# A change to a kernel

A Trainium2 kernel in raw Bass. Each change is traced through the code before it is run; then its result is given, and at the end why.

## The inputs

From the reference program:

~~~python
kernel_name = 'mk_perceiver_d2_seqx_r4_2e2080'
~~~

The reference program's inputs, by name, type and shape:

~~~text
x: float32 [1, 256, 512]
ctx_2048: float32 [1, 4096, 512]
L0_xattn_Wq: float32 [512, 512]
L0_xattn_Wk: float32 [512, 512]
L0_xattn_Wv: float32 [512, 512]
L0_attn_Wq: float32 [512, 512]
L0_attn_bq: float32 [512]
L0_attn_Bq: float32 [16, 512]
L0_attn_Aq: float32 [512, 16]
L0_attn_Wk: float32 [512, 512]
L0_attn_bk: float32 [512]
L0_attn_Bk: float32 [16, 512]
L0_attn_Ak: float32 [512, 16]
L0_attn_Wv: float32 [512, 512]
L0_attn_bv: float32 [512]
L0_attn_Bv: float32 [16, 512]
L0_attn_Av: float32 [512, 16]
L0_attn_Wo: float32 [512, 512]
L0_attn_bo: float32 [512]
L0_attn_Bo: float32 [16, 512]
L0_attn_Ao: float32 [512, 16]
L0_ffn_gate_w: float32 [16, 512]
L0_ffn_w_gate: float32 [16, 512, 352]
L0_ffn_w_up: float32 [16, 512, 352]
L0_ffn_w_down: float32 [16, 352, 512]
L0_ffn_ws_gate: float32 [512, 704]
L0_ffn_ws_up: float32 [512, 704]
L0_ffn_ws_down: float32 [704, 512]
L1_xattn_wq: float32 [512, 512]
L1_xattn_bq: float32 [512]
L1_xattn_wkv: float32 [1024, 512]
L1_xattn_bkv: float32 [1024]
L1_xattn_wp: float32 [512, 512]
L1_xattn_bp: float32 [512]
L1_attn_wq: float32 [512, 512]
L1_attn_wk: float32 [512, 128]
L1_attn_wv: float32 [512, 128]
L1_attn_wo: float32 [512, 512]
L1_ffn_wg: float32 [32, 512]
L1_ffn_w1: float32 [32, 512, 192]
L1_ffn_v1: float32 [32, 512, 192]
L1_ffn_w2: float32 [32, 192, 512]
~~~

## The kernel

This version passes the check below. Parts that the changes do not touch are left out, as marked.

~~~python
from contextlib import ExitStack
import concourse.bass as bass
import numpy as np
from concourse import mybir
F32 = mybir.dt.float32
F32R = mybir.dt.float32r
F16 = mybir.dt.float16
BF16 = mybir.dt.bfloat16
I32 = mybir.dt.int32
ALU = mybir.AluOpType
ACT = mybir.ActivationFunctionType
AX = mybir.AxisListType.X
P = 128
D = 512
NC = D // P
L = 256
NT = L // P
M = 4096
MT = M // P
LN_EPS = 1e-5
ROUND = 12582912.0
class Shared:
    pass
def stage_setup(nc, ctx, A):
    g = Shared()
    g.x = ctx.enter_context(nc.sbuf_tensor("x_res", [P, NT, D], F32))
    g.xn = ctx.enter_context(nc.sbuf_tensor("x_norm", [P, NT, D], F32))
    g.xnT = ctx.enter_context(nc.sbuf_tensor("x_norm_T", [P, NC, L], F32))
    g.ident = ctx.enter_context(nc.sbuf_tensor("ident", [P, P], F32))
    g.ident16 = ctx.enter_context(nc.sbuf_tensor("ident16", [P, P], F16))
# ... lines 31 to 37 stand in the diff
    loaded = ctx.enter_context(nc.semaphore("x_loaded"))
    cleared = ctx.enter_context(nc.semaphore("ident_cleared"))
    made = ctx.enter_context(nc.semaphore("ident_made"))
    with nc.semaphore("first_of_stages") as first:
        g.stage_semaphores = range(first.num, 256)
    with nc.Block() as block:
        @block.sync
        def _(sp):
            sp.dma_start(g.x[:, :, :], A["x"]).then_inc(loaded, 16)
            sp.wait_ge(loaded, 16)
        @block.gpsimd
        def _(pool):
            pool.memset(g.ident[:, :], 0.0).then_inc(cleared, 1)
            pool.memset(g.ones[:, :], 1.0)
            pool.memset(g.neg_half[:, :], -0.5)
            pool.memset(g.zeros[:, :], 0.0)
# ... lines 54 to 59 left out
def stage_layernorm(nc, g, tag, prefetch):
    with ExitStack() as ctx:
# ... lines 62 to 67 left out
        with nc.Block() as block:
# ... lines 69 to 74 left out
            def _(dve):
# ... lines 76 to 81 left out
                dve.tensor_scalar(veps[:, :], mv[:, :, 1], LN_EPS, None, ALU.add).then_inc(g.var_ready, 1)
# ... lines 83 to 105 left out
def stage_finish(nc, ctx, g, out):
    stored = ctx.enter_context(nc.semaphore("out_stored"))
# ... lines 108 to 112 left out
XH = 32
XHD = D // XH
XP = XH // 2
XG = XH // 4
RMS_EPS = 1e-6
class WeightSplit:
    def __init__(self, nc, ctx, tag, src, raw, hi, lo):
        self.src, self.raw, self.hi, self.lo = src, raw, hi, lo
        self.loaded = [ctx.enter_context(nc.semaphore(f"{tag}loaded{c}")) for c in range(NC)]
        self.rounded = ctx.enter_context(nc.semaphore(tag + "rounded"))
    def load(self, sp):
        for c in range(NC):
            sp.dma_start(self.raw[:, c, :], self.src[:, c, :]).then_inc(self.loaded[c], 16)
    def round(self, act, c):
        act.wait_ge(self.loaded[c], 16)
        act.activation(self.hi[:, c, :], self.raw[:, c, :], ACT.Copy).then_inc(self.rounded, 1)
    def rest(self, eng, c):
        eng.wait_ge(self.rounded, c + 1)
        return eng.tensor_tensor(self.lo[:, c, :], self.raw[:, c, :], self.hi[:, c, :].bitcast(F32), ALU.subtract)
def product3(pe, out, a, b, start, stop):
    pe.matmul(out, a[0], b[0], start=start, stop=False, skip_group_check=True)
    pe.matmul(out, a[1], b[0], start=False, stop=False, skip_group_check=True)
    return pe.matmul(out, a[0], b[1], start=False, stop=stop, skip_group_check=True)
RSQRT_STEPS = 10
def rsqrt(dve, y, x, t, done, count):
    dve.tensor_scalar(y.bitcast(I32), x.bitcast(I32), -0.5, 1597463007.0, ALU.mult, ALU.add).then_inc(done, 1)
    for i in range(3):
        dve.wait_ge(done, count + 3 * i + 1)
        dve.tensor_tensor(t, y, y, ALU.mult).then_inc(done, 1)
        dve.wait_ge(done, count + 3 * i + 2)
        dve.scalar_tensor_tensor(out=t, in0=t, scalar=-0.5, in1=x, op0=ALU.mult, op1=ALU.mult).then_inc(done, 1)
        dve.wait_ge(done, count + 3 * i + 3)
        dve.scalar_tensor_tensor(out=y, in0=t, scalar=1.5, in1=y, op0=ALU.add, op1=ALU.mult).then_inc(done, 1)
    dve.wait_ge(done, count + RSQRT_STEPS)
def heads_of(a, d):
    return a.rearrange("p (h d) -> p h d", d=d)
def stage_cross0(nc, g, A):
    with ExitStack() as ctx:
        def sb(name, shape, dt):
# ... lines 152 to 366 stand in the diff
                    dve.tensor_tensor(k_stack[:, :, 2, :], k3, k_stack[:, :, 0, :],
# ... lines 368 to 449 stand in the diff
                dve.tensor_tensor(g.x[:, :, :], g.x[:, :, :], o[:, :, :], ALU.add)
def attention_core(nc, g, tag, pairs, scale, q_of, k_of, pv_of, mask, outT):
    LAG, TAKE_LAG, S_BANKS, SLOTS = 4, 2, 4, 5
    items = pairs * NT
    with ExitStack() as ctx:
        def sb(name, shape, dt):
            return ctx.enter_context(nc.sbuf_tensor(tag + name, shape, dt))
        def sem(name):
            return ctx.enter_context(nc.semaphore(tag + name))
        masked = sb("masked", [P, SLOTS, 2, L], F32) if mask is not None else None
        probs = sb("probs", [P, SLOTS, 2, L], F32)
        probsT = sb("probsT", [P, 2, NT, 2, L], F32)
        peak = sb("peak", [P, items, 2], F32)
        shift = sb("shift", [P, items, 2], F32)
        total = sb("total", [P, items, 2], F32)
        inverse = sb("inverse", [P, items, 2], F32)
        (scores_ready, masked_ready, peak_ready, shift_ready, exps_ready, inverse_ready, probs_a_ready, probs_b_ready, turned,
         probsT_ready, pv_done) = (sem(n) for n in ("scores_ready", "masked_ready", "peak_ready", "shift_ready",
                                                    "exps_ready", "inverse_ready", "probs_a_ready", "probs_b_ready", "turned",
                                                    "probsT_ready", "pv_done"))
        with nc.Block() as block:
            @block.tensor
            def _(pe):
                def turn(i):
# ... lines 474 to 482 left out
                    last.then_inc(turned, 1)
                def values(p):
                    pe.wait_ge(probsT_ready, NT * p + NT)
                    for v, a, kt, o, start in pv_of(p):
                        last = pe.matmul(o, v, probsT[:, p % 2, kt, a, :], start=start, stop=True,
                                         skip_group_check=True)
                    last.then_inc(pv_done, 1)
                for i in range(items + LAG + 1):
                    if i < items:
                        if i >= S_BANKS:
                            pe.wait_ge(exps_ready, 2 * (i - S_BANKS) + 2)
                        pe.matmul(g.bank[i % S_BANKS][:, :], q_of(i // 2, i % 2), k_of(i // 2),
                                  start=True, stop=True).then_inc(scores_ready, 1)
# ... lines 496 to 550 left out
            def _(act):
                def exps(i):
# ... lines 553 to 555 left out
                    for a in range(2):
                        s = (masked[:, i % SLOTS, a, :] if mask is not None
                             else g.bank[i % S_BANKS][:, a * L:(a + 1) * L])
                        act.activation(probs[:, i % SLOTS, a, :], s, ACT.Exp, bias=shift[:, i, a:a + 1],
                                       scale=scale, accum_out=total[:, i, a:a + 1]).then_inc(exps_ready, 1)
# ... lines 561 to 576 left out
def stage_attn0(nc, g, A):
    with ExitStack() as ctx:
        def sb(name, shape, dt):
            return ctx.enter_context(nc.sbuf_tensor("a0_" + name, shape, dt))
        def sem(name):
            return ctx.enter_context(nc.semaphore("a0_" + name))
# ... lines 583 to 591 left out
        w_loaded = [sem("w_loaded_" + n) for n in names]
        down_loaded, up_loaded, low_made, low_cleared, pad_cleared, q_done, k_done, v_done, lowo_made = (
            sem(n) for n in ("down_loaded", "up_loaded", "low_made", "low_cleared", "pad_cleared", "q_done",
                             "k_done", "v_done", "lowo_made"))
        def prefetch(sp):
            sp.dma_start(down[:, :, :, :], A["a0_down"]).then_inc(down_loaded, 16)
            sp.dma_start(up[:, :, :], A["a0_up"]).then_inc(up_loaded, 16)
            for n in (1, 0, 2, 3):
                sp.dma_start(w[n][:, :, :], A["a0_w" + names[n] + "T"]).then_inc(w_loaded[n], 16)
# ... lines 601 to 689 left out
B_H, B_HD, B_KV = 32, 16, 8
def stage_attn1(nc, g, A):
    with ExitStack() as ctx:
        def sb(name, shape, dt):
            return ctx.enter_context(nc.sbuf_tensor("a1_" + name, shape, dt))
        def sem(name):
            return ctx.enter_context(nc.semaphore("a1_" + name))
        wq = sb("wq", [P, NC, D], F32)
        wk = sb("wk", [P, NC, D], F32)
        wv = sb("wv", [P, NC, B_KV * B_HD], F32)
        wo = sb("wo", [P, NC, D], F32)
        rows = sb("rows", [P, 8], F32)
# ... lines 702 to 706 left out
        wq_loaded, wk_loaded, wv_loaded, wo_loaded, rows_loaded, v_cleared, mask_cleared, q_done, k_done, v_done = (
            sem(n) for n in ("wq_loaded", "wk_loaded", "wv_loaded", "wo_loaded", "rows_loaded", "v_cleared",
                             "mask_cleared", "q_done", "k_done", "v_done"))
        def prefetch(sp):
            for dst, name, s in ((wk, "a1_wk", wk_loaded), (wq, "a1_wq", wq_loaded), (wv, "a1_wv", wv_loaded),
                                 (wo, "a1_wo", wo_loaded)):
                sp.dma_start(dst[:, :, :], A[name]).then_inc(s, 16)
            sp.dma_start(rows[:, :], A["rows16"]).then_inc(rows_loaded, 16)
# ... lines 715 to 790 left out
Y_H, Y_HD = 16, 32
# ... lines 792 to 794 left out
    T = range(len(tiles))
# ... lines 796 to 811 left out
def stage_cross1(nc, g, A):
    with ExitStack() as ctx:
        def sb(name, shape, dt, c=ctx):
            return c.enter_context(nc.sbuf_tensor("x1_" + name, shape, dt))
        def sem(name):
            return ctx.enter_context(nc.semaphore("x1_" + name))
        keys_dram = nc.dram_tensor("x1_keys_dram", (MT // 2, 2, P, NC, 2 * P), F32, kind="Internal").ap()
        wpT = sb("wpT", [P, NC, D], F32)
        q_stack = sb("q_stack", [P, Y_H, L], F32R)
        bias = sb("bias", [P, 2, NC], F32)
        vals = sb("vals", [P, MT, D], F32)
# ... lines 823 to 828 left out
        ctx_raw = sb("ctx_raw", [P, 2, NC, 2 * P], F32, pass_scope)
        ctx_loaded = [sem("ctx_loaded0"), sem("ctx_loaded1")]
        w_hi = sb("w_hi", [P, NC, 2 * D], F32R, pass_scope)
        w_lo = sb("w_lo", [P, NC, 2 * D], F32R, pass_scope)
        with ExitStack() as c1:
            wq = sb("wq", [P, NC, D], F32, c1)
# ... lines 835 to 927 left out
        with ExitStack() as c2:
            ctx_hi = sb("ctx_hi", [P, 2, NC, 2 * P], F32R, c2)
            ctx_lo = sb("ctx_lo", [P, 2, NC, 2 * P], F32R, c2)
            keys = sb("keys", [P, 2, NC, 2 * P], F32, c2)
# ... lines 932 to 936 left out
                sem(n) for n in ("ctx_hi_ready", "ctx_split", "unit_done", "unit_taken", "keys_hi_ready",
                                 "scores_ready", "scores_read"))
            CHUNKS, UNITS, STEPS, BANKS = MT // 4, 4, 4, 4
            def turns(eng, body):
                with eng.Fori(0, CHUNKS // 2 - 1) as i:
                    body(2 * i, 0, True, True)
                    body(2 * i + 1, 1, True, True)
                body(CHUNKS - 2, 0, True, False)
                body(CHUNKS - 1, 1, False, False)
# ... lines 946 to 948 left out
                    def load(n, s):
                        sp.dma_start(ctx_raw[:, s, :, :], A["ctxT2"][n]).then_inc(ctx_loaded[s], 16)
# ... lines 951 to 956 left out
                    def turn(i, u):
                        for s in range(2):
                            sp.wait_ge(ctx_split, 2 * i + s + 1)
                            load(2 * i + s + 2, s)
                            store(2 * i + s, s, u)
# ... lines 962 to 982 left out
                    def body(k, u, prep, more):
                        if prep:
                            for s in range(2):
                                low(2 * k + 2 + s, s, 1 - u)
# ... lines 987 to 1082 left out
        k_stack = sb("k_stack", [P, 2, Y_H, 2 * P], F32R)
# ... lines 1084 to 1090 left out
        with nc.sbuf_tensor("x1_peak", [P, NT, Y_H], F32) as peak, nc.sbuf_tensor("x1_peakT", [Y_H, L], F32R) as peakT:
# ... lines 1092 to 1123 left out
        with ExitStack() as c4:
            v_now = sb("v_now", [P, 2, D], F32, c4)
            PE_SUMS = (2, 3)
            RING, LAG, BANKS = Y_PAIRS, 4, 4
            probs = sb("probs", [P, RING, 2 * L], F32, c4)
# ... lines 1129 to 1152 left out
                    def body(T, v, first, prep):
                        if prep:
                            pool.wait_ge(pv_done, 8 * T + RING)
                            fetch(T + 1, 1 - v % 2)
# ... lines 1157 to 1238 left out
            oT = sb("oT", [P, 4, L], F32, c5)
# ... lines 1240 to 1313 left out
def stage_moe(nc, g, A, tag, experts, best, hidden, shared, normalise):
# ... lines 1315 to 1319 left out
    rows = [slice(0, w) for w in widths]
# ... lines 1321 to 1323 left out
    with ExitStack() as ctx:
        def sb(name, shape, dt, c=ctx):
            return c.enter_context(nc.sbuf_tensor(tag + name, shape, dt))
        def sem(name):
            return ctx.enter_context(nc.semaphore(tag + name))
# ... lines 1329 to 1351 left out
        gu_rounded, w_rounded, gu_split, w_split, gu_done, silu_ready, h_ready, h_rounded, h_split, y_done, y_added = (
# ... lines 1353 to 1366 left out
        def prefetch(sp):
            sp.dma_start(gate[:, :, :], A[tag + "gate"]).then_inc(gate_loaded, 16)
            for e in range(2):
                load_up(sp, e, e)
                load_down(sp, e, e)
        stage_layernorm(nc, g, "ln_" + tag, prefetch)
        def turns(eng, body):
            with eng.Fori(0, total // 2 - 1) as i:
                body(2 * i, 0, True, True)
                body(2 * i + 1, 1, True, True)
            body(total - 2, 0, True, False)
            body(total - 1, 1, False, False)
        with nc.Block() as block:
# ... lines 1380 to 1443 left out
                def body(e, u, prep, more):
                    if more:
                        split_down(e + 2, u)
# ... lines 1447 to 1450 left out
            def _(dve):
# ... lines 1452 to 1495 left out
                def add(e, u, t):
# ... lines 1497 to 1525 left out
            def _(pe):
# ... lines 1527 to 1544 left out
                def down(e, u):
                    pe.wait_ge(w_split, e + 1)
# ... lines 1547 to 1562 left out
                def body(e, u, prep, more):
                    if prep:
                        up(e + 1, 1 - u)
                    down(e, u)
# ... lines 1567 to 1571 left out
STAGES = {"x0": stage_cross0, "a0": stage_attn0, "m0": stage_moe0,
          "x1": stage_cross1, "a1": stage_attn1, "m1": stage_moe1}
def perceiver(nc, A, out, stages=tuple(STAGES)):
    with ExitStack() as ctx:
        g = stage_setup(nc, ctx, A)
        for name in stages:
            STAGES[name](nc, g, A)
        stage_finish(nc, ctx, g, out)
def chunked(w):
    return np.ascontiguousarray(w.reshape(-1, P, w.shape[-1]).transpose(1, 0, 2))
def lay_out(inputs):
    a = {k: np.asarray(v) for k, v in inputs.items()}
    ctx_rows = a["ctx_2048"][0]
    out = {
        "x": np.ascontiguousarray(a["x"][0].reshape(NT, P, D).transpose(1, 0, 2)),
        "ctxT": np.ascontiguousarray(ctx_rows.reshape(MT, P, NC, P).transpose(0, 3, 2, 1).reshape(MT, P, D)),
# ... lines 1588 to 1594 stand in the diff
    for n in "qkvo":
        out[f"a0_w{n}T"] = chunked(a[f"L0_attn_W{n}"].T)
    out["a1_wq"] = chunked(a["L1_attn_wq"])
    wk = a["L1_attn_wk"].reshape(D, B_KV, 1, B_HD)
    out["a1_wk"] = chunked(np.broadcast_to(wk, (D, B_KV, B_H // B_KV, B_HD)).reshape(D, D))
    out["a1_wv"] = chunked(a["L1_attn_wv"])
    out["a1_wo"] = chunked(a["L1_attn_wo"])
    out["rows16"] = np.ascontiguousarray(np.repeat(np.eye(8, dtype=np.float32), B_HD, axis=0))
    out["ctxT2"] = np.ascontiguousarray(ctx_rows.reshape(MT // 2, 2 * P, NC, P).transpose(0, 3, 2, 1))
    out["x1_wq"] = chunked(a["L1_xattn_wq"])
    out["x1_wp"] = chunked(a["L1_xattn_wp"])
    out["x1_wkvT"] = chunked(a["L1_xattn_wkv"].T)
    out["x1_bias"] = np.ascontiguousarray(
        np.stack([a["L1_xattn_bq"], a["L1_xattn_bkv"][:D]]).reshape(2, NC, P).transpose(2, 0, 1))
    out["x1_bv"] = np.ascontiguousarray(np.broadcast_to(a["L1_xattn_bkv"][None, D:], (P, D)))
    out["x1_bp"] = np.ascontiguousarray(a["L1_xattn_bp"][None])
    def experts(tag, gate, wg, wu, wd):
        out[tag + "gate"] = chunked(gate.T)
        gu = np.concatenate([wg, wu], axis=2)
        rest = wg.shape[2] % P
# ... lines 1615 to 1619 left out
        return np.stack(np.split(w, 2, axis=axis))
# ... lines 1621 to 1626 left out
def kernel(**inputs):
# ... lines 1628 to 1631 left out
    A = {name[3:]: nc.dram_tensor(name, array.shape, mybir.dt.from_np(array.dtype), kind="ExternalInput").ap()
# ... lines 1633 to 1637 left out
~~~

## The check

Each version is built for the chip and then run in the instruction-level simulator with its race detector on. The run must end, and the outputs must be finite and agree with the reference within bounds. A version can fail by a data race, a semaphore race, a deadlock, NaN or inf, wrong values, a read of memory that it has not written, or a refusal by the build. The simulator fills memory that was never written with NaN and refuses most reads of bytes that still belong to an earlier tile.

## Change 1, to the kernel above

~~~diff
--- before.py
+++ after.py
@@ -31,7 +31,8 @@
     g.ones = ctx.enter_context(nc.sbuf_tensor("ones", [P, P], F32))
     g.zeros = ctx.enter_context(nc.sbuf_tensor("zeros", [P, 512], BF16))
     g.neg_half = ctx.enter_context(nc.sbuf_tensor("neg_half", [P, 64], F32))
-    g.bank = [ctx.enter_context(nc.psum_tensor(f"bank{i}", [P, 512], F32)) for i in range(8)]
+    g.psum = ctx.enter_context(nc.psum_tensor("psum", [P, 8, 512], F32))
+    g.bank = [g.psum[:, i, :] for i in range(8)]
     g.norms = 0
     g.step, g.var_ready, g.rstd_ready, g.normed, g.turned = (
         ctx.enter_context(nc.semaphore("norm_" + n)) for n in ("step", "var_ready", "rstd_ready", "normed", "turned"))
@@ -152,215 +153,275 @@
             return ctx.enter_context(nc.sbuf_tensor("x0_" + name, shape, dt))
         def sem(name):
             return ctx.enter_context(nc.semaphore("x0_" + name))
-        q_pad = sb("q_pad", [P, XP, 2 * L], F16)
+        HH, HP, HG = XH // 2, XH // 4, XH // 8
+        HW = HH * XHD
+        STEPS = 2 * MT
+        SLOTS = 4
+        K_STEPS = RSQRT_STEPS + 2
+        q_rows = sb("q_rows", [P, XP, L], F16)
+        w_raw = sb("w_raw", [P, NC, 2 * D], F32)
         w_hi = sb("w_hi", [P, NC, 2 * D], F32R)
         w_lo = sb("w_lo", [P, NC, 2 * D], F32R)
-        ctx_raw = sb("ctx_raw", [P, 2, NC * P], F32)
-        ctx_loaded = [sem("ctx_loaded0"), sem("ctx_loaded1")]
+        ctx_raw = sb("ctx_raw", [P, SLOTS, NC * P], F32)
+        ctx_loaded = [sem(f"ctx_loaded{n}") for n in range(SLOTS)]
         wq = sb("wq", [P, NC, D], F32)
+        wq_loaded = sem("wq_loaded")
+        w_loaded = [[sem(f"w_loaded{half}{c}") for c in range(NC)] for half in range(2)]
+        def load_context(sp, n, row):
+            sp.dma_start(ctx_raw[:, n, :], A["ctxT"][row]).then_inc(ctx_loaded[n], 16)
+        def prefetch(sp):
+            sp.dma_start(wq[:, :, :], A["x0_wqT"]).then_inc(wq_loaded, 16)
+            load_context(sp, 0, 0)
+            for half in range(2):
+                cols = slice(half * D, (half + 1) * D)
+                for c in range(NC):
+                    sp.dma_start(w_raw[:, c, cols], A["x0_wkvT"][:, c, cols]).then_inc(w_loaded[half][c], 16)
+                for n in range(1, SLOTS):
+                    if half == 0:
+                        load_context(sp, n, n)
+        stage_layernorm(nc, g, "ln_x0_", prefetch)
         q_sq = sb("q_sq", [P, NT, D], F32)
-        q_ss = sb("q_ss", [P, NT, XH], F32)
-        q_rs = sb("q_rs", [P, NT, XH], F32)
-        q_tmp = sb("q_tmp", [P, XH], F32)
+        q_ss = sb("q_ss", [P, NT * XH], F32)
+        q_rs = sb("q_rs", [P, NT * XH], F32)
+        q_tmp = sb("q_tmp", [P, NT * XH], F32)
         qn = sb("qn", [P, NT, D], F32)
         q_stack = sb("q_stack", [P, NT, XH, 4, XHD], F16)
-        kv_raw = sb("kv_raw", [P, NC, 2 * D], F32)
-        kv = WeightSplit(nc, ctx, "x0w_", A["x0_wkvT"], kv_raw, w_hi, w_lo)
-        wq_loaded = sem("wq_loaded")
-        def load_context(sp, n):
-            sp.dma_start(ctx_raw[:, n, :], A["ctxT"][n]).then_inc(ctx_loaded[n], 16)
-        def prefetch(sp):
-            sp.dma_start(wq[:, :, :], A["x0_wqT"]).then_inc(wq_loaded, 16)
-            load_context(sp, 0)
-            kv.load(sp)
-            load_context(sp, 1)
-        stage_layernorm(nc, g, "ln_x0_", prefetch)
-        ctx_hi = sb("ctx_hi", [P, 2, NC * P], F32R)
-        ctx_lo = sb("ctx_lo", [P, 2, NC * P], F32R)
-        sq = sb("sq", [P, D], F32)
-        ss = sb("ss", [P, XH], F32)
-        ms = sb("ms", [P, XH], F32)
-        rs = sb("rs", [P, XH], F32)
-        rs_tmp = sb("rs_tmp", [P, XH], F32)
-        kn = sb("kn", [P, D], F32)
-        k_stack = sb("k_stack", [P, XH, 4, XHD], F16)
-        keysT = sb("keysT", [P, 2, XP, P], F16)
-        vals = sb("vals", [P, 2, XH, XHD + 1], F32)
-        probs = sb("probs", [P, 4, 2 * L], F32)
+        ctx_hi = sb("ctx_hi", [P, SLOTS, NC * P], F32R)
+        ctx_lo = sb("ctx_lo", [P, SLOTS, NC * P], F32R)
+        sq = sb("sq", [P, 2, HW], F32)
+        ss = sb("ss", [P, 2 * HH], F32)
+        ms = sb("ms", [P, 2 * HH], F32)
+        rs = sb("rs", [P, 2 * HH], F32)
+        rs_tmp = sb("rs_tmp", [P, 2 * HH], F32)
+        k_raw = sb("k_raw", [P, SLOTS, HW], F32)
+        kn = sb("kn", [P, HW], F32)
+        k_stack = sb("k_stack", [P, HH, 4, XHD], F16)
+        keysT = sb("keysT", [P, 2, HP, P], F16)
+        vals = sb("vals", [P, 2, HH, XHD + 1], F32)
+        probs = sb("probs", [P, HG, 4 * L], F32)
         oT = sb("oT", [P, XG, L], F32)
         rsum = sb("rsum", [P, NT, XH], F32)
         o = sb("o", [P, NT, D], F32)
-        (q_projected, q_squared, q_step, q_stacked, q_turned, q_placed, pad_cleared, w_split_even, w_split_odd) = (
+        (q_projected, q_squared, q_step, q_stacked, q_turned, q_placed, w_rounded, w_split) = (
             sem(n) for n in ("q_projected", "q_squared", "q_step", "q_stacked", "q_turned", "q_placed",
-                             "pad_cleared", "w_split_even", "w_split_odd"))
-        (ctx_hi_ready, ctx_split, consts_ready, k_projected, v_projected, k_squared, k_step, k_scaled, k_stacked,
-         turned_a, turned_b, keys_a_ready, keys_b_ready, vals_ready, scores_ready, probs_ready, pv_done) = (
+                             "w_rounded", "w_split"))
+        (ctx_hi_ready, ctx_split, consts_ready, k_projected, v_projected, k_squared, k_copied, k_step, k_scaled,
+         k_stacked, turned, keys_ready, vals_ready, scores_ready, probs_ready, pv_done, acc_taken) = (
              sem(n) for n in (
-                 "ctx_hi_ready", "ctx_split", "consts_ready", "k_projected", "v_projected", "k_squared", "k_step",
-                 "k_scaled", "k_stacked", "turned_a", "turned_b", "keys_a_ready", "keys_b_ready", "vals_ready",
-                 "scores_ready", "probs_ready", "pv_done"))
+                 "ctx_hi_ready", "ctx_split", "consts_ready", "k_projected", "v_projected", "k_squared", "k_copied",
+                 "k_step", "k_scaled", "k_stacked", "turned", "keys_ready", "vals_ready", "scores_ready",
+                 "probs_ready", "pv_done", "acc_taken"))
         oT_ready, oT_turned, rsum_ready, o_ready = (sem(n) for n in ("oT_ready", "oT_turned", "rsum_ready",
                                                                     "o_ready"))
-        acc, s_bank, k_bank, v_bank = g.bank[0:4], g.bank[4:6], g.bank[6], g.bank[7]
-        SCORE_BANKS, PROB_GROUPS = 2, 2
-        K_AT = {0: (0, 1), 1: (2,), 2: (3,)}
-        V_AT = {3: (0,), 4: (1,), 5: (2,), 6: (3,)}
-        SQUARE_AFTER, VALUES_AFTER = 5, 13
-        TURN_A, TURN_B = 7, 1
-        K_STEPS = RSQRT_STEPS + 2
+        acc, s_bank, kv_bank, turn_bank = g.bank[0:2], g.bank[2:6], g.bank[6], g.bank[7]
+        k_part, v_part = kv_bank[:, 0:HW], kv_bank[:, HW:2 * HW]
         def turns(eng, body):
-            body(0, 0, True, True, first=True)
-            with eng.Fori(0, MT // 2 - 2) as i:
-                body(2 * i + 1, 1, True, True)
-                body(2 * i + 2, 0, True, True)
-            body(MT - 3, 1, True, True)
-            body(MT - 2, 0, True, False)
-            body(MT - 1, 1, False, False)
+            for half in range(2):
+                at = half * MT
+                body(at, 0, at)
+                with eng.Fori(0, MT // SLOTS - 1) as i:
+                    for u in range(SLOTS):
+                        body(4 * i + at + 1 + u, (1 + u) % SLOTS, at + 1)
+                for n in range(at + MT - 3, at + MT):
+                    body(n, n % SLOTS, n)
+        def half_of(n):
+            return n // MT
         with nc.Block() as block:
             @block.sync
             def _(sp):
-                with sp.Fori(0, MT // 2 - 1) as i:
-                    for u in range(2):
-                        sp.wait_ge(ctx_split, 2 * i + u + 1)
-                        sp.dma_start(ctx_raw[:, u, :], A["ctxT"][2 * i + u + 2]).then_inc(ctx_loaded[u], 16)
+                with sp.Fori(0, MT // SLOTS - 1) as i:
+                    for u in range(SLOTS):
+                        sp.wait_ge(ctx_split, 4 * i + u + 1)
+                        load_context(sp, u, 4 * i + u + SLOTS)
+                with sp.Fori(0, MT // SLOTS) as i:
+                    for u in range(SLOTS):
+                        sp.wait_ge(ctx_split, 4 * i + u + MT - SLOTS + 1)
+                        load_context(sp, u, 4 * i + u)
             @block.gpsimd
             def _(pool):
                 pool.memset(vals[:, :, :, XHD:XHD + 1], 1.0).then_inc(consts_ready, 1)
-                pool.memset(q_pad[:, :, :].rearrange("p a n -> p (a n)").bitcast(F32), 0.0).then_inc(pad_cleared, 1)
-                for c in (1, 3):
-                    kv.rest(pool, c).then_inc(w_split_odd, 1)
             @block.tensor
             def _(pe):
-                def project(n, s, c, half):
-                    if c == 0 and half == 0:
-                        pe.wait_ge(ctx_split, n + 1)
+                def project(s, c, out, at):
                     a = [b[:, s, c * P:(c + 1) * P] for b in (ctx_hi, ctx_lo)]
-                    w = [b[:, c, half * D:(half + 1) * D] for b in (w_hi, w_lo)]
-                    last = product3(pe, (k_bank, v_bank)[half][:, :], a, w, c == 0, c == NC - 1)
-                    if c == NC - 1:
-                        last.then_inc((k_projected, v_projected)[half], 1)
-                def turn(n, half):
-                    if half:
-                        pe.wait_ge(vals_ready, n + 1)
-                    else:
-                        pe.wait_ge(k_stacked, n + 1)
-                    bank = (k_bank, v_bank)[half][:, :].bitcast(F16)
-                    for i in range(XP // 2):
-                        p = half * (XP // 2) + i
-                        last = pe.transpose(bank[:, i * P:(i + 1) * P], k_stack[:, 2 * p:2 * p + 2, :, :].rearrange("p h s d -> p (h s d)"),
+                    w = [b[:, c, at:at + HW] for b in (w_hi, w_lo)]
+                    return product3(pe, out, a, w, c == 0, c == NC - 1)
+                def keys(n, s, half, out):
+                    pe.wait_ge(ctx_split, n + 1)
+                    for c in range(NC):
+                        if isinstance(n, int) and n == 0:
+                            pe.wait_ge(w_split, c + 1)
+                        last = project(s, c, out, half * D)
+                    last.then_inc(k_projected, 1)
+                def values(s, half, out):
+                    for c in range(NC):
+                        last = project(s, c, out, half * D + HW)
+                    last.then_inc(v_projected, 1)
+                def turn(n):
+                    pe.wait_ge(k_stacked, n + 1)
+                    for p in range(HP):
+                        last = pe.transpose(turn_bank.bitcast(F16)[:, p * P:(p + 1) * P],
+                                            k_stack[:, 2 * p:2 * p + 2, :, :].rearrange("p h s d -> p (h s d)"),
                                             g.ident16[:, :])
-                    last.then_inc((turned_a, turned_b)[half], 1)
-                def values(T, u, grp):
-                    pe.wait_ge(probs_ready, 16 * T + 2 * grp + 2 + SCORE_BANKS)
+                    last.then_inc(turned, 1)
+                def score(n, s, half, grp):
+                    pe.wait_ge(probs_ready, 4 * n + grp + 1)
+                    for b in range(2):
+                        for a in range(2):
+                            rows = slice(64 * a, 64 * a + 64)
+                            last = pe.matmul(s_bank[2 * (grp % 2) + a][:, b * L:(b + 1) * L],
+                                             keysT[rows, s % 2, 2 * grp + b, :],
+                                             q_rows[rows, half * HP + 2 * grp + b, :], start=True, stop=True)
+                    last.then_inc(scores_ready, 1)
+                def weigh(n, s, grp):
+                    pe.wait_ge(probs_ready, 4 * n + grp + 1 + 2)
                     for q in range(4):
-                        p, a = 2 * grp + q // 2, q % 2
+                        at = (q % 2) * 2 * L + (q // 2) * L
                         last = pe.matmul(acc[grp // 2][32 * q:32 * q + XHD + 1, (grp % 2) * L:(grp % 2 + 1) * L],
-                                         vals[:, u, 4 * grp + q, :], probs[:, p % 4, a * L:(a + 1) * L],
+                                         vals[:, s % 2, 4 * grp + q, :], probs[:, grp, at:at + L],
                                          start=False, stop=False, skip_group_check=True)
                     last.then_inc(pv_done, 1)
+                def clear():
+                    for b in acc:
+                        pe.matmul(b, g.zeros[:, 0:P], g.zeros[:, :], start=True, stop=False, skip_group_check=True)
                 pe.wait_ge(wq_loaded, 16)
                 for t in range(NT):
                     for c in range(NC):
-                        last = pe.matmul(s_bank[t][:, :], g.xnT[:, c, t * P:(t + 1) * P], wq[:, c, :],
+                        last = pe.matmul(s_bank[t], g.xnT[:, c, t * P:(t + 1) * P], wq[:, c, :],
                                          start=(c == 0), stop=(c == NC - 1))
                     last.then_inc(q_projected, 1)
-                for half in range(2):
-                    for c in range(NC):
-                        if half == 0:
-                            pe.wait_ge((w_split_even, w_split_odd)[c % 2], c // 2 + 1)
-                        project(0, 0, c, half)
-                pe.wait_ge(q_stacked, NT)
+                keys(0, 0, 0, k_part)
+                keys(1, 1, 0, turn_bank[:, 0:HW])
+                values(0, 0, turn_bank[:, HW:2 * HW])
+                pe.wait_ge(k_copied, 1)
+                keys(2, 2, 0, k_part)
+                pe.wait_ge(q_stacked, 1)
                 for p in range(XP):
-                    o16 = acc[p // 4][:, :].bitcast(F16)
+                    o16 = (acc + s_bank[2:4])[p // 4].bitcast(F16)
                     for t in range(NT):
                         last = pe.transpose(o16[:, (p % 4) * L + t * P:(p % 4) * L + (t + 1) * P],
                                             q_stack[:, t, 2 * p:2 * p + 2, :, :].rearrange("p h s d -> p (h s d)"),
                                             g.ident16[:, :])
                     if p % 4 == 3:
                         last.then_inc(q_turned, 1)
-                turn(0, 0)
-                pe.wait_ge(q_placed, 8)
-                for b in acc:
-                    pe.matmul(b[:, :], g.zeros[:, 0:P], g.zeros[:, :], start=True, stop=False,
-                              skip_group_check=True)
+                pe.wait_ge(k_copied, 2)
+                pe.wait_ge(vals_ready, 1)
+                turn(0)
+                pe.wait_ge(q_placed, 4)
+                clear()
                 pe.wait_ge(consts_ready, 1)
-                def body(T, u, prep, split, first=False):
-                    for grp in range(XP // 2):
-                        if grp == 0:
-                            pe.wait_ge(keys_a_ready, T + 1)
-                        if grp == TURN_B:
-                            turn(T, 1)
-                        if grp == 3:
-                            pe.wait_ge(keys_b_ready, T + 1)
-                        for b in range(2):
-                            j = 2 * grp + b
-                            pe.wait_ge(probs_ready, 16 * T + j + 1)
-                            pe.matmul(s_bank[b][:, :], keysT[:, u, j, :], q_pad[:, j, :], start=True,
-                                      stop=True).then_inc(scores_ready, 1)
-                        if prep:
-                            for c in K_AT.get(grp, ()):
-                                project(T + 1, 1 - u, c, 0)
-                            for c in V_AT.get(grp, ()):
-                                project(T + 1, 1 - u, c, 1)
-                            if grp == TURN_A:
-                                turn(T + 1, 0)
-                        if grp >= 1:
-                            values(T, u, grp - 1)
-                        elif not first:
-                            values(T - 1, 1 - u, XP // 2 - 1)
+                def body(n, s, at):
+                    half = half_of(at)
+                    pe.wait_ge(keys_ready, n + 1)
+                    for grp in (0, 1):
+                        score(n, s, half, grp)
+                    if at:
+                        for grp in (2, 3):
+                            weigh(n - 1, (s + 3) % SLOTS, grp)
+                    if at + 3 < STEPS:
+                        pe.wait_ge(k_copied, n + 3)
+                        pe.wait_ge(vals_ready, n + 1)
+                        if at + 3 == MT:
+                            pe.wait_ge(w_split, 2 * NC)
+                        keys(n + 3, (s + 3) % SLOTS, half_of(at + 3), k_part)
+                    if at + 1 < STEPS:
+                        turn(n + 1)
+                    for grp in (2, 3):
+                        score(n, s, half, grp)
+                    if at == MT:
+                        pe.wait_ge(acc_taken, 2)
+                        clear()
+                    pe.wait_ge(vals_ready, n + 1)
+                    for grp in (0, 1):
+                        weigh(n, s, grp)
+                    if at + 1 < STEPS:
+                        if at + 3 < STEPS:
+                            pe.wait_ge(k_copied, n + 4)
+                        values((s + 1) % SLOTS, half_of(at + 1), v_part)
                 turns(pe, body)
-                values(MT - 1, 1, XP // 2 - 1)
+                for grp in (2, 3):
+                    weigh(STEPS - 1, (STEPS - 1) % SLOTS, grp)
             @block.scalar
             def _(act):
-                def square(n):
+                def round_w(half, c):
+                    act.wait_ge(w_loaded[half][c], 16)
+                    cols = slice(half * D, (half + 1) * D)
+                    act.activation(w_hi[:, c, cols], w_raw[:, c, cols], ACT.Copy).then_inc(w_rounded, 1)
+                def take_keys(n, s, src):
                     act.wait_ge(k_projected, n + 1)
-                    act.activation(sq[:, :], k_bank[:, :], ACT.Square).then_inc(k_squared, 1)
-                def take_values(n, s):
+                    act.activation(sq[:, s % 2, :], src, ACT.Square).then_inc(k_squared, 1)
+                    act.activation(k_raw[:, s, :], src, ACT.Copy).then_inc(k_copied, 1)
+                def take_values(n, s, src):
                     act.wait_ge(v_projected, n + 1)
-                    act.activation(vals[:, s, :, 0:XHD], heads_of(v_bank[:, :], XHD), ACT.Copy).then_inc(vals_ready, 1)
-                act.sem_inc(probs_ready, SCORE_BANKS)
-                kv.round(act, 0)
-                kv.round(act, 1)
+                    act.activation(vals[:, s % 2, :, 0:XHD], heads_of(src, XHD), ACT.Copy).then_inc(vals_ready, 1)
+                act.sem_inc(probs_ready, 2)
+                for c in range(NC):
+                    round_w(0, c)
                 for t in range(NT):
                     act.wait_ge(q_projected, t + 1)
-                    act.activation(q_sq[:, t, :], s_bank[t][:, :], ACT.Square).then_inc(q_squared, 1)
-                    kv.round(act, 2 + t)
-                square(0)
-                take_values(0, 0)
-                act.wait_ge(pad_cleared, 1)
-                for b in range(4):
+                    act.activation(q_sq[:, t, :], s_bank[t], ACT.Square).then_inc(q_squared, 1)
+                take_keys(0, 0, k_part)
+                act.wait_ge(v_projected, 1)
+                take_keys(1, 1, turn_bank[:, 0:HW])
+                take_values(0, 0, turn_bank[:, HW:2 * HW])
+                for c in range(NC):
+                    round_w(1, c)
+                for b in (0, 2):
                     act.wait_ge(q_turned, b + 1)
-                    v = acc[b][:, :].bitcast(F16).rearrange("p (a n) -> p a n", a=4)
-                    act.activation(q_pad[0:64, 4 * b:4 * b + 4, 0:L], v[0:64], ACT.Copy).then_inc(q_placed, 1)
-                def body(T, u, prep, split, first=False):
-                    for j in range(XP):
-                        act.wait_ge(scores_ready, 16 * T + j + 1)
-                        if j % 2 == 0:
-                            act.wait_ge(pv_done, 8 * T + j // 2 + 1)
-                        act.activation(probs[:, j % 4, :], s_bank[j % 2][:, :], ACT.Exp).then_inc(probs_ready, 1)
-                        if prep and j == SQUARE_AFTER:
-                            square(T + 1)
-                        if prep and j == VALUES_AFTER:
-                            take_values(T + 1, 1 - u)
+                    act.activation(q_rows[:, 4 * b:4 * b + 4, :].rearrange("p a n -> p (a n)"),
+                                   (acc + s_bank[2:4])[b].bitcast(F16), ACT.Copy).then_inc(q_placed, 1)
+                act.wait_ge(k_step, 1)
+                take_keys(2, 2, k_part)
+                def body(n, s, at):
+                    def exps(grp):
+                        act.wait_ge(scores_ready, 4 * n + grp + 1)
+                        act.wait_ge(pv_done, 4 * n + grp + 1)
+                        act.activation(probs[:, grp, :],
+                                       g.psum[:, 2 + 2 * (grp % 2):4 + 2 * (grp % 2), :].rearrange("p b n -> p (b n)"),
+                                       ACT.Exp).then_inc(probs_ready, 1)
+                    exps(0)
+                    exps(1)
+                    if at == MT:
+                        act.wait_ge(pv_done, 4 * MT + HG)
+                        act.activation(oT[:, 0:2, :].rearrange("p a n -> p (a n)"), acc[0],
+                                       ACT.Copy).then_inc(acc_taken, 1)
+                    if at + 3 < STEPS:
+                        if s % 2:
+                            act.wait_ge(k_step, 6 * n + 7)
+                        take_keys(n + 3, (s + 3) % SLOTS, k_part)
+                    exps(2)
+                    exps(3)
+                    if at + 1 < STEPS:
+                        take_values(n + 1, s + 1, v_part)
                 turns(act, body)
             @block.vector
             def _(dve):
                 def split_ctx(n, s):
-                    dve.wait_ge(ctx_loaded[s], 16 * (n // 2 + 1) if isinstance(n, int) else n * 8 + 16 - 8 * s)
+                    dve.wait_ge(ctx_loaded[s], 16 * (n // 4 + 1) if isinstance(n, int) else n * 4 + 16 - 4 * s)
                     dve.tensor_copy(ctx_hi[:, s, :], ctx_raw[:, s, :]).then_inc(ctx_hi_ready, 1)
                     dve.wait_ge(ctx_hi_ready, n + 1)
                     dve.tensor_tensor(ctx_lo[:, s, :], ctx_raw[:, s, :], ctx_hi[:, s, :].bitcast(F32),
                                       ALU.subtract).then_inc(ctx_split, 1)
-                def stack(n):
-                    dve.wait_ge(k_squared, n + 1)
-                    dve.tensor_reduce(ss[:, :], heads_of(sq[:, :], XHD), AX, ALU.add).then_inc(k_step, 1)
-                    dve.wait_ge(k_step, K_STEPS * n + 1)
+                def split_w(half, c):
+                    dve.wait_ge(w_rounded, NC * half + c + 1)
+                    cols = slice(half * D, (half + 1) * D)
+                    dve.tensor_tensor(w_lo[:, c, cols], w_raw[:, c, cols], w_hi[:, c, cols].bitcast(F32),
+                                      ALU.subtract).then_inc(w_split, 1)
+                def norm_two(n):
+                    count = n * (K_STEPS // 2)
+                    dve.wait_ge(k_squared, n + 2)
+                    dve.tensor_reduce(ss[:, :], sq[:, :, :].rearrange("p a (h d) -> p (a h) d", d=XHD), AX,
+                                      ALU.add).then_inc(k_step, 1)
+                    dve.wait_ge(k_step, count + 1)
                     dve.tensor_scalar(ms[:, :], ss[:, :], 1.0 / XHD, RMS_EPS, ALU.mult, ALU.add).then_inc(k_step, 1)
-                    dve.wait_ge(k_step, K_STEPS * n + 2)
-                    rsqrt(dve, rs[:, :], ms[:, :], rs_tmp[:, :], k_step, K_STEPS * n + 2)
-                    scale = rs[:, :].unsqueeze(2).to_broadcast([P, XH, XHD])
-                    k3 = heads_of(kn[:, :], XHD)
-                    raw3 = heads_of(k_bank[:, :], XHD)
+                    dve.wait_ge(k_step, count + 2)
+                    rsqrt(dve, rs[:, :], ms[:, :], rs_tmp[:, :], k_step, count + 2)
+                def stack(n, s):
+                    scale = rs[:, (s % 2) * HH:(s % 2 + 1) * HH].unsqueeze(2).to_broadcast([P, HH, XHD])
+                    raw3, k3 = heads_of(k_raw[:, s, :], XHD), heads_of(kn[:, :], XHD)
+                    dve.wait_ge(k_copied, n + 1)
+                    if not (isinstance(n, int) and n == 0):
+                        dve.wait_ge(turned, n)
                     dve.tensor_tensor(k_stack[:, :, 0, :], raw3, scale, ALU.mult).then_inc(k_scaled, 1)
                     dve.tensor_tensor(k3, raw3, scale, ALU.mult).then_inc(k_scaled, 1)
                     dve.wait_ge(k_scaled, 3 * n + 2)
@@ -368,82 +429,91 @@
                                       ALU.subtract).then_inc(k_scaled, 1)
                     dve.wait_ge(k_scaled, 3 * n + 3)
                     dve.tensor_copy(k_stack[:, :, 1::2, :], k_stack[:, :, 0::2, :]).then_inc(k_stacked, 1)
-                def take_keys_a(n, s):
-                    dve.wait_ge(turned_a, n + 1)
-                    dve.tensor_copy(keysT[:, s, 0:XP // 2, :].rearrange("p a n -> p (a n)"),
-                                    k_bank[:, :].bitcast(F16)).then_inc(keys_a_ready, 1)
-                def take_keys_b(n, s):
-                    dve.wait_ge(turned_b, n + 1)
-                    dve.tensor_copy(keysT[:, s, XP // 2:XP, :].rearrange("p a n -> p (a n)"),
-                                    v_bank[:, :].bitcast(F16)).then_inc(keys_b_ready, 1)
-                dve.sem_inc(pv_done, PROB_GROUPS)
+                def take_turned(n, s):
+                    dve.wait_ge(turned, n + 1)
+                    dve.tensor_copy(keysT[:, s % 2, :, :].rearrange("p a n -> p (a n)"),
+                                    turn_bank.bitcast(F16)).then_inc(keys_ready, 1)
+                dve.sem_inc(pv_done, HG)
                 split_ctx(0, 0)
-                kv.rest(dve, 0).then_inc(w_split_even, 1)
-                for t in range(NT):
-                    count = t * (RSQRT_STEPS + 5)
+                for c in range(NC):
+                    split_w(0, c)
+                split_ctx(1, 1)
+                for t in range(NT):
                     dve.wait_ge(q_squared, t + 1)
-                    dve.tensor_reduce(q_ss[:, t, :], heads_of(q_sq[:, t, :], XHD), AX, ALU.add).then_inc(q_step, 1)
-                    dve.wait_ge(q_step, count + 1)
-                    dve.tensor_scalar(q_ss[:, t, :], q_ss[:, t, :], XHD * RMS_EPS, None, ALU.add).then_inc(q_step, 1)
-                    dve.wait_ge(q_step, count + 2)
-                    rsqrt(dve, q_rs[:, t, :], q_ss[:, t, :], q_tmp[:, :], q_step, count + 2)
-                    scale = q_rs[:, t, :].unsqueeze(2).to_broadcast([P, XH, XHD])
-                    q3 = heads_of(qn[:, t, :], XHD)
-                    raw3 = heads_of(s_bank[t][:, :], XHD)
+                    dve.tensor_reduce(q_ss[:, t * XH:(t + 1) * XH], heads_of(q_sq[:, t, :], XHD), AX,
+                                      ALU.add).then_inc(q_step, 1)
+                dve.wait_ge(q_step, NT)
+                dve.tensor_scalar(q_ss[:, :], q_ss[:, :], XHD * RMS_EPS, None, ALU.add).then_inc(q_step, 1)
+                dve.wait_ge(q_step, NT + 1)
+                rsqrt(dve, q_rs[:, :], q_ss[:, :], q_tmp[:, :], q_step, NT + 1)
+                count = NT + 1 + RSQRT_STEPS
+                for t in range(NT):
+                    scale = q_rs[:, t * XH:(t + 1) * XH].unsqueeze(2).to_broadcast([P, XH, XHD])
+                    raw3 = heads_of(s_bank[t], XHD)
                     dve.tensor_tensor(q_stack[:, t, :, 0, :], raw3, scale, ALU.mult).then_inc(q_step, 1)
-                    dve.tensor_tensor(q3, raw3, scale, ALU.mult).then_inc(q_step, 1)
-                    dve.wait_ge(q_step, count + RSQRT_STEPS + 4)
-                    dve.tensor_tensor(q_stack[:, t, :, 1, :], q3, q_stack[:, t, :, 0, :],
+                    dve.tensor_tensor(heads_of(qn[:, t, :], XHD), raw3, scale, ALU.mult).then_inc(q_step, 1)
+                for t in range(NT):
+                    dve.wait_ge(q_step, count + 2 * NT)
+                    dve.tensor_tensor(q_stack[:, t, :, 1, :], heads_of(qn[:, t, :], XHD), q_stack[:, t, :, 0, :],
                                       ALU.subtract).then_inc(q_step, 1)
-                    dve.wait_ge(q_step, count + RSQRT_STEPS + 5)
-                    dve.tensor_copy(q_stack[:, t, :, 2:4, :], q_stack[:, t, :, 0:2, :]).then_inc(q_stacked, 1)
-                    if t == 0:
-                        kv.rest(dve, 2).then_inc(w_split_even, 1)
-                stack(0)
-                dve.wait_ge(pad_cleared, 1)
-                for b in range(4):
+                dve.wait_ge(q_step, count + 3 * NT)
+                dve.tensor_copy(q_stack[:, :, :, 2:4, :].rearrange("p t h s d -> p (t h) (s d)"),
+                                q_stack[:, :, :, 0:2, :].rearrange("p t h s d -> p (t h) (s d)")
+                                ).then_inc(q_stacked, 1)
+                norm_two(0)
+                stack(0, 0)
+                split_ctx(2, 2)
+                for b in (1, 3):
                     dve.wait_ge(q_turned, b + 1)
-                    v = acc[b][:, :].bitcast(F16).rearrange("p (a n) -> p a n", a=4)
-                    dve.tensor_copy(q_pad[64:128, 4 * b:4 * b + 4, L:2 * L], v[64:128]).then_inc(q_placed, 1)
-                take_keys_a(0, 0)
-                split_ctx(1, 1)
-                def body(T, u, prep, split, first=False):
-                    take_keys_b(T, u)
-                    if split:
-                        dve.wait_ge(v_projected, T + 1)
-                        split_ctx(T + 2, u)
-                    if prep:
-                        stack(T + 1)
-                        take_keys_a(T + 1, 1 - u)
+                    dve.tensor_copy(q_rows[:, 4 * b:4 * b + 4, :].rearrange("p a n -> p (a n)"),
+                                    (acc + s_bank[2:4])[b].bitcast(F16)).then_inc(q_placed, 1)
+                take_turned(0, 0)
+                split_ctx(3, 3)
+                def body(n, s, at):
+                    if at + 1 < STEPS:
+                        stack(n + 1, (s + 1) % SLOTS)
+                    if at + 4 < STEPS:
+                        dve.wait_ge(v_projected, n + 1)
+                        split_ctx(n + 4, s)
+                    if at == MT:
+                        dve.wait_ge(pv_done, 4 * MT + HG)
+                        dve.tensor_copy(oT[:, 2:4, :].rearrange("p a n -> p (a n)"), acc[1]).then_inc(acc_taken, 1)
+                    if at + 1 < STEPS:
+                        take_turned(n + 1, s + 1)
+                    if s % 2 == 0 and at + 3 < STEPS:
+                        norm_two(n + 2)
+                    if at == 0:
+                        for c in range(NC):
+                            split_w(1, c)
                 turns(dve, body)
         with nc.Block() as block:
             @block.scalar
             def _(act):
-                for b in range(4):
-                    act.activation(oT[:, 2 * b:2 * b + 2, :].rearrange("p a n -> p (a n)"), g.bank[b][:, :],
+                for b in range(2):
+                    act.activation(oT[:, 4 + 2 * b:6 + 2 * b, :].rearrange("p a n -> p (a n)"), acc[b],
                                    ACT.Copy).then_inc(oT_ready, 1)
             @block.tensor
             def _(pe):
-                for t in range(NT):
-                    for grp in range(XG):
-                        if t == 0 and grp % 2 == 0:
-                            pe.wait_ge(oT_ready, grp // 2 + 1)
-                        last = pe.transpose(g.bank[4 + 2 * t + grp // 4][:, (grp % 4) * P:(grp % 4 + 1) * P],
-                                            oT[:, grp, t * P:(t + 1) * P], g.ident[:, :])
-                    last.then_inc(oT_turned, 1)
+                for i in range(2):
+                    for t in range(NT):
+                        for grp in range(4 * i, 4 * i + 4):
+                            if i and t == 0 and grp % 2 == 0:
+                                pe.wait_ge(oT_ready, grp // 2 - 1)
+                            last = pe.transpose(g.bank[4 + 2 * t + i][:, (grp % 4) * P:(grp % 4 + 1) * P],
+                                                oT[:, grp, t * P:(t + 1) * P], g.ident[:, :])
+                        last.then_inc(oT_turned, 1)
             @block.vector
             def _(dve):
-                for t in range(NT):
-                    dve.wait_ge(oT_turned, t + 1)
-                    for i in range(2):
-                        v = g.bank[4 + 2 * t + i][:, :].rearrange("p (h d) -> p h d", d=32)
+                for i in range(2):
+                    for t in range(NT):
+                        dve.wait_ge(oT_turned, 2 * i + t + 1)
+                        v = heads_of(g.bank[4 + 2 * t + i][:, :], 32)
                         dve.reciprocal(rsum[:, t, 16 * i:16 * i + 16], v[:, :, XHD]).then_inc(rsum_ready, 1)
-                for t in range(NT):
-                    for i in range(2):
-                        v = g.bank[4 + 2 * t + i][:, :].rearrange("p (h d) -> p h d", d=32)
-                        dve.wait_ge(rsum_ready, 2 * NT)
-                        dve.tensor_tensor(o[:, t, i * L:(i + 1) * L].rearrange("p (h d) -> p h d", d=XHD),
-                                          v[:, :, 0:XHD],
+                for i in range(2):
+                    for t in range(NT):
+                        v = heads_of(g.bank[4 + 2 * t + i][:, :], 32)
+                        dve.wait_ge(rsum_ready, 2 * i + t + 1)
+                        dve.tensor_tensor(heads_of(o[:, t, i * L:(i + 1) * L], XHD), v[:, :, 0:XHD],
                                           rsum[:, t, 16 * i:16 * i + 16].unsqueeze(2).to_broadcast([P, 16, XHD]),
                                           ALU.mult).then_inc(o_ready, 1)
                 dve.wait_ge(o_ready, 2 * NT)
@@ -1588,7 +1658,9 @@
         "x0_wqT": chunked(a["L0_xattn_Wq"].T),
     }
     kv = np.concatenate([a["L0_xattn_Wk"], a["L0_xattn_Wv"]], axis=0)
-    out["x0_wkvT"] = chunked(np.concatenate([kv[0::2], kv[1::2]], axis=0).T)
+    wk, wv = kv[0::2], kv[1::2]
+    out["x0_wkvT"] = chunked(np.concatenate([w[D // 2 * half:D // 2 * (half + 1)] for half in range(2)
+                                             for w in (wk, wv)], axis=0).T)
     out["a0_down"] = np.ascontiguousarray(np.stack([chunked(a[f"L0_attn_B{n}"].T) for n in "qkvo"], axis=2))
     out["a0_up"] = np.ascontiguousarray(np.stack(
         [np.concatenate([a[f"L0_attn_A{n}"].T, a[f"L0_attn_b{n}"][None]], axis=0) for n in "qkvo"], axis=1))
~~~

### Trace

1. Hunks in order.
- Setup: eight `bank{i}` tensors become one `psum` [P, 8, 512], and `g.bank[i]` are slices of it.
- cross0 buffers: `q_rows`, `w_raw`, four-slot `ctx_raw`/`ctx_hi`/`ctx_lo`, `k_raw`, two-slot `sq`, `vals` and `keysT`, `probs` [P, 4, 1024]. Semaphores change with them. acc = banks 0-1, scores = 2-5, `kv_bank` = 6, `turn_bank` = 7.
- `turns` now runs 64 steps in two halves of heads; the SP, PE, ACT and DVE bodies are rewritten.
- Output block: `oT` is half filled early, and the transposes run per half.
- `lay_out`: the columns of `x0_wkvT` are grouped by half.

2. Constants. XH=32 gives HH=16, HP=8, HG=4, HW=256; MT=32, STEPS=64, K_STEPS=12. Cross0 takes about 149 KiB per partition and the shared buffers about 14.5 KiB, well under the usable space.

3. Do the weights match their readers? Half h occupies columns 512h..512h+511: 256 of keys, then 256 of values. `keys` reads at `half * D` and `values` at `half * D + HW`. Heads 16h..16h+15 meet `q_rows` index `half * HP + ...`. They agree.

4. Prologue, bank 7. `keys(1)` writes columns 0:256 and `values(0)` writes 256:512. ACT could read the first part during the second write, but `act.wait_ge(v_projected, 1)` precedes `take_keys(1, ...)`. `turn(0)` comes after `k_copied` 2 and `vals_ready` 1. Bank 6 is reused by `keys(2)` only after `k_copied` 1.

5. Prologue, q. `q_step`: 2 reductions, 1 add, 10 rsqrt steps = 13, then 4 products = 17 and 2 subtractions = 19; the waits outside `rsqrt` are 2, 3, 17 and 19. The q transposes fill banks 0, 1, 4, 5; `q_placed` 4 is the sum of two ACT and two DVE increments, so nothing partial satisfies it. Score writes to banks 2 and 3 follow `q_stacked`, after DVE's raw reads.

6. Prologue liveness. DVE: split 0, weights, split 1, q, `norm_two(0)` (k_squared 2), `stack(0)`, split 2, q copies, `take_turned(0)`, split 3. PE's `keys(2)` needs `ctx_split` 3, which needs nothing later from PE. ACT's `k_step` 1 comes from `norm_two(0)`. This chain moves.

7. Scores. The two row tiles (partitions 0-63 and 64-127) write different banks, `s_bank[2 * (grp % 2) + a]`, as the Trainium skill's PSUM page requires of row tiles. The exp reads both banks as 1024 contiguous words; `at = (q % 2) * 2 * L + (q // 2) * L` picks head 4·grp+q. With the initial 2, `probs_ready >= 4n+grp+1` means that the bank pair's previous exp is done, and `+2` means that this one is.

8. `probs` and `pv_done`. DVE adds 4 at the start; `4n+grp+1` asks for weigh(n-1, grp). PE's first increment follows ACT's first exp, which waited for DVE's increment, so the mixed sources are ordered.

9. Bank 6 in steady state. `keys(n+3)` waits for `k_copied` n+3 and `vals_ready` n+1; `values(n+1)` waits for `k_copied` n+4. PE never writes there under an ACT read. The start flag of one half of the bank only clears bits of a finished group.

10. `sq` and `k_step`. At n=1, ACT's `6 * n + 7` = 13 is the reduction of `norm_two(2)` (count 12, plus 1). At n=59 it is 361, and `norm_two(60)` counts from 360. Both agree. `k_raw` slot reuse is covered through `keys_ready`, `turned` and `k_stacked`.

11. Half change at step 32. `weigh(31, 2..3)` runs first; both readers wait for `pv_done` 132 = 4 + 128; PE waits for `acc_taken` 2, then clears. `keys(32)` is in body 29, where `at + 3 == MT` gives the wait on `w_split` 8. Ordered.

12. Loop bounds. In the second half, `turns` gives body(32, 0, 32), then Fori over i=0..6 with n = 4i+33+u, so n = 33..60, each with `at` = 33, then 61, 62, 63 with true `at`. Each guard tests 33 in place of n, so the last trip needs testing: i=6, u=3, n=60, s=(1+3)%4=0.
- `at + 3 < STEPS`: `keys(63)` exists, fine.
- `at + 1 < STEPS`: 61 exists, fine.
- Norm: `norm_two(62)` exists, fine.
- `at + 4 < STEPS`: 37 < 64 is true, so DVE issues `split_ctx(64, 0)`. Tiles run only from 0 to 63.

13. Does that extra split block? n is a register expression, so the wait is `n * 4 + 16 - 4 * s` = 256 + 16 = 272 on `ctx_loaded[0]`. Loads into slot 0: one in `prefetch`, 7 from SP's first loop (`MT // SLOTS - 1`), 8 from its second. That is 16 loads, 256. SP's last wait is `ctx_split` 60 and it issues nothing into slot 0 after. The formula itself is right: tile 60 asks for 256, the last load. No increment brings 272.

14. Could the range be shorter? If Fori excluded one more trip, steps would be skipped. The removed `turns` used the same form: 1 + 28 + 3 = 32 steps with bound `MT // 2 - 2` = 14. Seven trips of four match that. In the first half the same trip is n=28, where split 32 has a load, so only the second half fails.

15. Consequence. DVE has issued `stack(61)` and passed `v_projected` 61, then stands at `ctx_loaded[0] >= 272`. `take_turned(61)` never issues, `keys_ready` stays at 61, and PE in body 61 waits for 62. ACT then waits for scores of step 61. All remain blocked.

16. Output block, briefly. `oT` 0:4 is filled at step 32 and 4:8 in the new block with `oT_ready` 1 and 2; `oT_turned` and `rsum_ready` use 2i+t+1 throughout. No fault there, though it is not reached. Other stages' left-out uses of `g.bank` slices cannot be checked; the printed ones slice a [P, 512] view legally.

17. Weighing. No race or wrong operand was found before step 60. The unmet wait of 272 against a final 256 is certain on every schedule, so the forecast is a hang of DVE, then PE and ACT, near the end of cross0's second half.

Verdict before the run: it deadlocks (chance of passing: 3 in 100).

### Result

The version deadlocked.

~~~text
DeadlockException: Deadlock detected!
simulate(): machine quiescent with 6 timeline(s) still parked — deadlock:
  The program has branches, so an instruction said to be still to come may never run.
  Core 0: DVE is stuck at I-2837 (TensorCopy, kernel.py:401): x0_ctx_loaded0 (Sem109) is 256 and must be >= 272. Everything found on this core that adds to it has run; SP I-208 (DMACopy, kernel.py:171) is the last in program order.
  Core 0: PE is stuck at I-1549 (EventSemaphore, just before kernel.py:272): x0_keys_ready (Sem141) is 61 and must be >= 62. DVE I-2709 (TensorCopy, kernel.py:434) adds 1 on each pass of its loop, and DVE is stuck in that loop at I-2837; 5 more instructions would add to it.
  Core 0: PL is stuck at I-2931 (EventSemaphore, just after kernel.py:242): barrier_Pool_Activation_PE_DVE_SP_gather (Sem96) is 1 and must be >= 4. SP I-2987 (Drain, just before kernel.py:73) would add 1, but comes 1 instruction after I-2929, where SP is stuck; 82 more instructions would add to it.
  Core 0: ACT is stuck at I-2142 (EventSemaphore, just before kernel.py:379): x0_scores_ready (Sem143) is 244 and must be >= 245. PE I-1553 (Matmult, kernel.py:272) would add 1, but comes 4 instructions after I-1549, where PE is stuck; 11 more instructions would add to it.
  Core 0: SP is stuck at I-2929 (EventSemaphore): barrier_Pool_Activation_PE_DVE_SP_release (Sem97) is 0 and must be >= 1. PL I-2932 (EventSemaphore) would add 4, but comes 1 instruction after I-2931, where PL is stuck; 20 more instructions would add to it.
~~~

## Trying a fix

Steps 12 and 13 hold: DVE's x0_ctx_loaded0 wait for 272 against 256 is `split_ctx(64, 0)`, admitted by `at + 4 < STEPS` with `at` = 33 at n=60. That trip must leave the `Fori`, so the guard sees the true step; an extra load would only hide it.

~~~diff
--- before.py
+++ after.py
@@ -220,8 +220,8 @@
                 at = half * MT
                 body(at, 0, at)
-                with eng.Fori(0, MT // SLOTS - 1) as i:
+                with eng.Fori(0, MT // SLOTS - 2) as i:
                     for u in range(SLOTS):
                         body(4 * i + at + 1 + u, (1 + u) % SLOTS, at + 1)
-                for n in range(at + MT - 3, at + MT):
+                for n in range(at + MT - 7, at + MT):
                     body(n, n % SLOTS, n)
         def half_of(n):
~~~

Each half now runs 1 + 24 + 7 = 32 steps. In the second, the loop ends at n=56 with split 60, and n=57 to 59 split 61 to 63, each asking for 256; n=60 splits nothing. Slots `n % SLOTS` continue the loop's order, and unrolled step 28 asks for 144, its proper load. The risk is a fault in the last steps, the output block or later stages, none yet reached; the printed counts there agree, so passing is likely. Chance of passing: 90 in 100.

The patched version passed the check.

The patched version passed, so steps 61 to 63, the output block and the later stages, which the hang had hidden, ended within the bounds in the simulator; it was not run on a chip. The later stages are largely left out above, so for them the pass is the evidence, not a reading of the code. The patch cures the fault: `split_ctx(64, 0)` is no longer issued, and no wait is added. It gives up some loop compactness: the trip is also unrolled in the first half and for PE and ACT, where the printed guards needed no change.

## Why change 1 failed

The rule comes from the code: a guard tested once, at build time, for a whole `Fori` must give the right answer on every trip. For an upper bound such as this one the last trip decides. In `turns` the body gets the constant `at + 1` for its guards, while the lookahead of four steps in `split_ctx(n + 4, s)` needs the true step.

Before the change no stand-in was used. The calls passed literal flags, and `body(MT - 2, 0, True, False)` turned the split off by hand. The old loop ended at step 28, whose split of tile 30 exists.

A chip would hang too (not run): by the code nothing ever adds the missing 16, and the Trainium skill's page on hangs lists unsatisfiable semaphore waits as a usual cause.

The trace in hindsight. The forecast was right. Step 12 decided it by testing the last loop trip against the constant `at`; step 13 counted the loads, and step 15 named where PE and ACT would stand. The result settles the doubt of step 14 about the range of `Fori`: DVE did reach the trip n = 60. Step 16 rested partly on left-out lines for other uses of `g.bank`; the patched version keeps the `g.psum` slices and passes, so they are accepted, and its reading of the output block is borne out.

To carry over. When a loop body takes both a runtime index and a build-time stand-in for its guards, check that every guard gives the same answer with the true index of each trip. For upper bounds try the last trip, above all with the guard of the longest lookahead. Then compare the total of increments with the largest wait.
